# Linear attention, then six windowed-attention and gated feed-forward layers

A Trainium2 kernel in raw Bass, and a series of changes to it. Each change is traced through the code, then its result is given.

`layers` walks 96 steps, one per 128-row block and layer, and every compute engine runs its own `step(n, u)` stream in which work on blocks `n + 3` down to `n - 3` overlaps. The tensor engine projects, scores, transposes and multiplies into the PSUM regions `r0`, `r1` and `r2`, which `slots(u)` names `a`, `b` and `c`, and into `pm` for the narrow results. ScalarE copies, squares, exponentiates and applies Gelu; VectorE turns, masks, normalises and finds inverse roots by Newton steps in `root`; Pool adds, folds, scales and subtracts the row maximum. Counting semaphores order all of this: each producer adds to a named count, and each consumer waits for a value computed from `n`. Most buffers exist once or twice, so a count must also show that the old contents have been read.

## The inputs

The reference program's inputs, by name, type and shape:

~~~text
L0_attn_X: float32 [2, 1024, 128]
L0_attn_Wq: float32 [128, 128]
L0_attn_Wv: float32 [128, 128]
L0_attn_q_norm_w: float32 [16, 8]
L0_attn_v_norm_w: float32 [16, 8]
L0_ffn_Wqkv: float32 [6, 128, 3072]
L0_ffn_q_scale: float32 [6, 64]
L0_ffn_k_scale: float32 [6, 64]
L0_ffn_Wo: float32 [6, 1024, 128]
L0_ffn_ln_g: float32 [6, 128]
L0_ffn_ln_b: float32 [6, 128]
L0_ffn_W1: float32 [6, 128, 682]
L0_ffn_b1: float32 [6, 682]
L0_ffn_W2: float32 [6, 341, 128]
L0_ffn_b2: float32 [6, 128]
~~~

## The kernel

This version passes the check below. Parts that the changes do not touch are left out, as marked.

~~~python
from contextlib import ExitStack
import concourse.bass as bass
from concourse import mybir
ALU = mybir.AluOpType
ACT = mybir.ActivationFunctionType
AX = mybir.AxisListType
F32 = mybir.dt.float32
I32 = mybir.dt.int32
P = 128
LAYERS = 6
BATCH, SEQ = 2, 1024
BPB = SEQ // P
NB = BATCH * BPB
STEPS = LAYERS * NB
HEADS, DH = 16, 64
INNER = HEADS * DH
FT = INNER // P
WIN = 32
NW = P // WIN
FF = 341
FFT = [(0, 128), (128, 128), (256, FF - 256)]
LH, LD = 16, 8
SPREADS = 16 * 2 * (NW + 1)
MASKED = -4e37
SCORE_SCALE = 8.0
ROOTS = 2 * HEADS + 1
NEWTON = 3
ROOT_OPS = 3 + 3 * NEWTON
GUESS = float(0x5f3759df - 2 ** 22 - 2 ** 30)
def bcast(ap, axis, count):
    wide = ap.unsqueeze(axis)
    shape = list(wide.shape)
    shape[axis] = count
    return wide.broadcast_to(shape)
def build(nc, x_in, wqv_in, lin_w_in, wqkv_in, scales_in, wo_in, w1_in, b1_in, w2_in, cols_in,
          square_in, head_in, window_in, rope_in, out):
    with ExitStack() as ctx:
        def sb(name, shape, stack=ctx):
            return stack.enter_context(nc.sbuf_tensor(name, shape, F32))
        def sem(name, stack=ctx):
            return stack.enter_context(nc.semaphore(name))
        x1 = sb("x1", [P, NB, P])
        xT = sb("xT", [P, NB * P])
        square = sb("square", [P, 4, P])
        eps = sb("eps", [P, 2])
        ident, mean_w, causal, head_blocks = (square[:, k, :] for k in range(4))
        linear_attention(nc, ctx, x_in, wqv_in, lin_w_in, square_in, head_in, x1, xT, square, eps)
        layers(nc, ctx, wqkv_in, scales_in, wo_in, w1_in, b1_in, w2_in, cols_in, window_in, rope_in,
               xT, ident, mean_w, eps)
        last_norm(nc, ctx, x1, xT, ident, eps, out)
class Norm:
    def __init__(self, nc, ctx, tag, eps):
        self.eps = eps
        def sb(name, shape):
            return ctx.enter_context(nc.sbuf_tensor(f"{tag}_{name}", shape, F32))
        def sem(name):
            return ctx.enter_context(nc.semaphore(f"{tag}_{name}"))
        self.sq, self.mean, self.var = sb("sq", [P, NB, P]), sb("mean", [P, NB]), sb("var", [P, NB])
        self.std, self.rstd = sb("std", [P, NB]), sb("rstd", [P, NB])
        self.summed, self.meaned, self.centered = sem("summed"), sem("meaned"), sem("centered")
        self.squared, self.varsum, self.rooted = sem("squared"), sem("varsum"), sem("rooted")
        self.inverted, self.done = sem("inverted"), sem("done")
# ... lines 63 to 74 left out
    def scalar(self, act, k, dst):
        act.wait_ge(self.centered, k)
        act.activation(self.sq[:, :, :], dst, ACT.Square).then_inc(self.squared, 1)
        act.wait_ge(self.varsum, k)
        act.activation(self.std[:, :], self.var[:, :], ACT.Sqrt, scale=1.0 / P, bias=self.eps)\
           .then_inc(self.rooted, 1)
def linear_attention(nc, outer, x_in, wqv_in, lin_w_in, square_in, head_in, x1, xT, square, eps):
    ident, _, causal, head_blocks = (square[:, k, :] for k in range(4))
    HALF = NB // 2
    NH2 = 2 * LH
    with ExitStack() as ctx:
        def sb(name, shape):
            return ctx.enter_context(nc.sbuf_tensor(name, shape, F32))
        def sem(name):
            return ctx.enter_context(nc.semaphore(name))
# ... lines 90 to 109 left out
        ps = ctx.enter_context(nc.psum_tensor("ps_lin", [P, 4096], F32))
# ... lines 111 to 123 left out
        x1_summed, xT_done, eps_set = sem("x1_summed"), sem("xT_done"), sem("eps_set")
        norm = Norm(nc, ctx, "ln", eps[:, 0:1])
        block = ctx.enter_context(nc.Block())
        @block.sync
        def _(sp):
            sp.dma_start(x[:, :, :], x_in.rearrange("(n p) d -> p n d", p=P)).then_inc(x_loaded, 16)
            sp.dma_start(square[:, :, :], square_in).then_inc(c_loaded, 16)
            sp.dma_start(head_of[:, :], head_in).then_inc(c_loaded, 16)
            sp.dma_start(wqv[:, :], wqv_in).then_inc(w_loaded, 16)
            sp.dma_start(lin_w[:, :], lin_w_in.partition_broadcast(P)).then_inc(w_loaded, 16)
        @block.tensor
        def _(pe):
# ... lines 136 to 153 left out
            def score(n, u):
                pe.wait_ge(staged, n + 1)
                pe.wait_ge(heads_cut, n + 1)
                for g in range(4):
                    last = pe.matmul(psa[:, g * 512:(g + 1) * 512], k_feat[:, u, :],
                                     q_heads[:, u, 4 * g:4 * g + 4, :], start=True, stop=True)
                last.then_inc(scored, 1)
            def outputs(n, u):
                pe.wait_ge(state_kept, n + 1)
                pe.matmul(ps_out, q_feat[:, u, :], state[:, :], start=True, stop=False,
                          skip_group_check=True)
                for h in range(LH):
                    v = qv[:, bass.ds(n, 1), P + LD * h:P + LD * (h + 1)]
                    last = pe.matmul(ps_out[:, LD * h:LD * (h + 1)], scores[:, u, h, :], v,
                                     start=False, stop=(h == LH - 1), skip_group_check=True)
                last.then_inc(out_done, 1)
                pe.matmul(ps_state, k_tok[:, u, :], qv[:, bass.ds(n, 1), P:2 * P], start=True, stop=True)\
                  .then_inc(state_done, 1)
            score(0, 0)
            def pair(i, last=False):
                for u in range(2):
                    pe.wait_ge(causal_cut, i + u + 1)
                    if last and u:
                        pe.wait_ge(out_copied, NB - 1)
                    else:
                        score(i + u + 1, 1 - u)
                    outputs(i + u, u)
# ... lines 181 to 188 left out
        def _(act):
# ... lines 190 to 193 left out
            for g, src in enumerate((psb, psa)):
# ... lines 195 to 197 left out
                act.wait_ge(qv_summed, g + 1)
                act.activation(qvstd[:, :], qvss[:, :], ACT.Sqrt, scale=1.0 / LD, bias=eps[:, 1:2])\
                   .then_inc(qv_rooted, 1)
            act.wait_ge(qsT_done, 1)
            act.activation(qT[:, :], psa, ACT.Copy).then_inc(qsT_copied, 1)
            def stage(n, u):
                act.activation(k_feat[:, u, :], xnT[:, bass.ds(n * P, P)], ACT.Copy)
                act.activation(q_feat[:, u, :], qT[:, bass.ds(n * P, P)], ACT.Copy)
                act.activation(k_tok[:, u, :], xn[:, bass.ds(n, 1), :].rearrange("p a d -> p (a d)"), ACT.Copy)\
                   .then_inc(staged, 1)
# ... lines 208 to 211 left out
            def pair(i, last=False):
                for u in range(2):
                    n = i + u
                    act.wait_ge(out_done, n + 1)
                    act.activation(o[:, bass.ds(n, 1), :].rearrange("p a d -> p (a d)"), ps_out, ACT.Copy)\
                       .then_inc(out_copied, 1)
                    if not last:
                        act.wait_ge(state_done, n + 1)
                        stage(n + 2, u)
# ... lines 221 to 228 left out
        def _(dve):
# ... lines 230 to 242 left out
            def cut_heads(n, u):
                src = qT[:, bass.ds(n * P, P)]
                dve.tensor_tensor(q_heads[:, u, :, :], bcast(src, 1, LH), bcast(head_of[:, :], 2, P),
                                  ALU.mult).then_inc(heads_cut, 1)
            dve.wait_ge(qsT_copied, 1)
            cut_heads(0, 0)
            def step(n, u, last=False):
                if not last:
                    cut_heads(n + 1, 1 - u)
                dve.wait_ge(scored, n + 1)
                dve.tensor_tensor(scores[:, u, :, :], psa.rearrange("p (h q) -> p h q", h=LH),
                                  bcast(causal, 1, LH), ALU.mult).then_inc(causal_cut, 1)
                dve.wait_ge(state_done, n + 1)
                dve.tensor_tensor(delta[:, :], ps_state, head_blocks, ALU.mult).then_inc(delta_cut, 1)
                dve.wait_ge(delta_cut, n + 1)
            for b in range(BATCH):
                base = b * BPB
                dve.memset(state[:, :], 0.0).then_inc(state_kept, 1)
                def pair(i, last_of_row=False, last=False):
                    for u in range(2):
                        n = i + u
                        step(n, u, last=last and u == 1)
                        if not (last_of_row and u == 1):
                            dve.wait_ge(state_kept, n + 1)
                            dve.tensor_tensor(state[:, :], state[:, :], delta[:, :], ALU.add)\
                               .then_inc(state_kept, 1)
# ... lines 269 to 278 left out
        def _(pool):
            pool.memset(eps[:, 0:1], 1e-5).then_inc(eps_set, 1)
            pool.memset(eps[:, 1:2], 1e-8).then_inc(eps_set, 1)
            pool.wait_ge(w_loaded, 32)
            for g in range(2):
                pool.wait_ge(qv_scaled, g + 1)
                part = qv[:, g * HALF:(g + 1) * HALF, :]
                pool.tensor_tensor(part, part, bcast(lin_w[:, :], 1, HALF), ALU.mult).then_inc(qv_weighted, 1)
def layers(nc, outer, wqkv_in, scales_in, wo_in, w1_in, b1_in, w2_in, cols_in, window_in, rope_in,
           xT, ident, mean_w, eps):
    with ExitStack() as ctx:
        def sb(name, shape):
            return ctx.enter_context(nc.sbuf_tensor(name, shape, F32))
        def sem(name):
            return ctx.enter_context(nc.semaphore(name))
        def psum(name):
            return ctx.enter_context(nc.psum_tensor(name, [P, 1024], F32))
# ... lines 296 to 311 left out
        root = sb("root", [P, ROOTS])
        warm = sb("warm", [P, 1])
        rot = sb("rot", [P, 2, 2, HEADS, 2, DH // 2])
        rot_sin = sb("rot_sin", [P, 2, HEADS, 2, DH // 2])
# ... lines 316 to 336 left out
        names = (
            "tables_loaded wqkv_loaded wo_loaded w1_loaded w2_loaded v_spread "
            "q_proj k_proj v_proj qT_done kT_done scores_done pT_done vwin_free attnT_done wo_done "
            "mean_done var_done rstd_spread up_done down_done "
            "staged1 carried1 qT_copied kT_copied q_squared k_squared v_copied exped pT_copied attnT_copied "
            "xc_squared gelued warmed "
            "cleared tabled q_turned k_turned q_summed k_summed refined "
            "masked maxed summed inverted normed residual1 shifted2 carried2 centered hatted "
            "xn2_ready gated x_ready "
            "cleared_pool max_taken q_folded k_folded q_added q_scaled k_added k_scaled"
        ).split()
        S = {name: sem(name) for name in names}
        block = ctx.enter_context(nc.Block())
        AHEAD, BEHIND = 2, 3
        def runs(n):
            return not isinstance(n, int) or 0 <= n < STEPS
        def slots(u):
            return (r0, r1, r2) if u == 0 else (r0, r2, r1)
        def run(eng, step):
            for n in range(-AHEAD, 4):
                step(n, n % 2)
            with eng.Fori(2, STEPS // 2 - 1) as j:
                step(2 * j, 0)
                step(2 * j + 1, 1)
            for n in range(STEPS - 2, STEPS + BEHIND):
                step(n, n % 2)
        def slot(n):
            return xT[:, bass.ds((n % NB) * P, P)]
        @block.sync
        def _(sp):
# ... lines 367 to 372 left out
            def load_wqkv(layer):
                sp.dma_start(wqkv[:, bass.ds(layer % 2, 1), :], wqkv_in[bass.ds(layer, 1), :, :]
                             .rearrange("a p n -> p a n")).then_inc(S["wqkv_loaded"], 16)
            def load_wo(layer):
                sp.dma_start(wo[:, :, :], wo_in[bass.ds(layer, 1), :, :]
                             .rearrange("a (f p) n -> p (a f) n", p=P)).then_inc(S["wo_loaded"], 16)
            def load_w1(layer):
                sp.dma_start(w1[:, :], w1_in[bass.ds(layer, 1), :, :].rearrange("a p n -> p (a n)"))\
                  .then_inc(S["w1_loaded"], 16)
            def load_w2(layer):
                for t, (at, rows) in enumerate(FFT):
                    sp.dma_start(w2[0:rows, t, :], w2_in[bass.ds(layer, 1), at:at + rows, :]
                                 .rearrange("a p n -> p (a n)")).then_inc(S["w2_loaded"], 16)
            def spread_v(n, u):
                turn = n + 1 if isinstance(n, int) else sp.snap(n + 1)
                sp.wait_ge(S["v_copied"], turn)
                sp.wait_ge(S["vwin_free"], turn)
# ... lines 390 to 426 left out
        def _(pe):
            def project(n, u, k, dst, done):
                pe.wait_ge(S["staged1"], n + 1)
                pe.wait_ge(S["wqkv_loaded"], 16 * (n // NB + 1))
                for c in range(2):
                    w = wqkv[:, bass.ds((n // NB) % 2, 1), k * INNER + c * 512:k * INNER + (c + 1) * 512]
                    last = pe.matmul(dst[:, c * 512:(c + 1) * 512], xs1[:, u, 0:P],
                                     w.rearrange("p a n -> p (a n)"), start=True, stop=True)
                last.then_inc(S[done], 1)
            def transpose_all(dst, src, done):
                for f in range(FT):
                    last = pe.transpose(dst[:, f * P:(f + 1) * P], src[:, f * P:(f + 1) * P], ident)
                last.then_inc(S[done], 1)
            def score(n, u, dst):
                pe.wait_ge(S["qT_copied"], n + 1)
                pe.wait_ge(S["kT_copied"], n + 1)
                for f in range(FT):
                    for w in range(NW):
                        rows = slice(WIN * w, WIN * (w + 1))
                        last = pe.matmul(dst[rows, f * P:(f + 1) * P], qT[:, f, rows],
                                         kT[:, u, f, :, WIN * w:WIN * (w + 2)], start=True, stop=True)
                last.then_inc(S["scores_done"], 1)
            def attend(n, dst):
                pe.wait_ge(S["pT_copied"], n + 1)
                pe.wait_ge(S["v_spread"], SPREADS * (n + 1))
                for f in range(FT):
                    for w in range(NW):
                        rows = slice(WIN * w, WIN * (w + 1))
                        last = pe.matmul(dst[rows, f * P:(f + 1) * P], pT[:, f, rows], vwin[:, w, :, f, :],
                                         start=True, stop=True)
                last.then_inc(S["vwin_free"], 1)
            def out_project(n):
                pe.wait_ge(S["attnT_copied"], n + 1)
                pe.wait_ge(S["wo_loaded"], 16 * (n // NB + 1))
                for f in range(FT):
                    last = pe.matmul(pm[:, 512:512 + P], wo[:, f, :], attnT[:, f, :], start=(f == 0),
                                     stop=(f == FT - 1))
                last.then_inc(S["wo_done"], 1)
            def ff_mean(n):
                pe.wait_ge(S["residual1"], n + 1)
                pe.matmul(pm[:, 512:512 + P], mean_w, xs2[:, 0:P], start=True, stop=True).then_inc(S["mean_done"], 1)
            def ff_var(n):
                pe.wait_ge(S["xc_squared"], n + 1)
                if runs(n - 2):
                    pe.wait_ge(S["x_ready"], NB + n - 1)
                pe.matmul(pm[:, 0:P], xcsq[:, :], mean_w, start=True, stop=True)\
                  .then_inc(S["var_done"], 1)
            def spread_rstd(n):
                pe.wait_ge(S["refined"], ROOT_OPS * (n + 4))
                pe.matmul(pm[:, 0:P], root[:, 2 * HEADS:ROOTS].broadcast_to([P, P]), ident,
                          start=True, stop=True).then_inc(S["rstd_spread"], 1)
            def ff_up(n, dst):
                pe.wait_ge(S["xn2_ready"], n + 1)
                pe.wait_ge(S["w1_loaded"], 16 * (n // NB + 1))
                for half in range(2):
                    for t, (at, rows) in enumerate(FFT):
                        last = pe.matmul(dst[0:rows, 512 * half + t * P:512 * half + (t + 1) * P],
                                         w1[:, half * FF + at:half * FF + at + rows], xn2[:, :],
                                         start=True, stop=True)
                last.then_inc(S["up_done"], 1)
            def ff_down(n):
                pe.wait_ge(S["gated"], 3 * (n + 1))
                if runs(n + 1):
                    pe.wait_ge(S["hatted"], n + 2)
                pe.wait_ge(S["w2_loaded"], 48 * (n // NB + 1))
                for t, (at, rows) in enumerate(FFT):
                    last = pe.matmul(pm[:, 0:P], w2[0:rows, t, :], hid[0:rows, t, :], start=(t == 0),
                                     stop=(t == 2))
                last.then_inc(S["down_done"], 1)
            def step(n, u):
                a, b, c = slots(u)
                if runs(n):
                    if isinstance(n, int) and n == 0:
                        pe.wait_ge(S["k_turned"], 3 * 2)
                    score(n, u, c)
                if runs(n - 3):
                    if not runs(n):
                        pe.wait_ge(S["gated"], 3 * (n - 3))
                    ff_up(n - 3, a)
                if runs(n - 1):
                    out_project(n - 1)
                if runs(n + 2):
                    project(n + 2, u, 1, b, "k_proj")
                    if isinstance(n, int) and n == -1:
                        pe.wait_ge(S["q_turned"], 3)
                    if runs(n - 3):
                        pe.wait_ge(S["gated"], 3 * (n - 2))
                    project(n + 2, u, 0, a, "q_proj")
                if runs(n + 1):
                    if runs(n):
                        pe.wait_ge(S["masked"], n + 1)
                    else:
                        pe.wait_ge(S["k_turned"], 3)
                    project(n + 1, 1 - u, 2, c, "v_proj")
                if runs(n - 2):
                    spread_rstd(n - 2)
                if runs(n):
                    pe.wait_ge(S["exped"], n + 1)
                    if runs(n + 2):
                        pe.wait_ge(S["k_turned"], 3 * (n + 3))
                    transpose_all(b, probs[:, :, :].rearrange("p h k -> p (h k)"), "pT_done")
                if runs(n + 1):
                    pe.wait_ge(S["q_scaled"], n + 2)
                    pe.wait_ge(S["v_copied"], n + 2)
                    transpose_all(c, rot[:, 1 - u, 0, :, :, :].rearrange("p h a d -> p (h a d)"), "qT_done")
                if runs(n):
                    attend(n, b)
                if runs(n + 1):
                    if runs(n + 2):
                        pe.wait_ge(S["q_turned"], 3 * (n + 3))
                    elif runs(n - 3):
                        pe.wait_ge(S["gated"], 3 * (n - 2))
                    pe.wait_ge(S["k_scaled"], n + 2)
                    transpose_all(a, rot[:, 1 - u, 1, :, :, :].rearrange("p h a d -> p (h a d)"), "kT_done")
                if runs(n - 1):
                    ff_mean(n - 1)
                if runs(n - 3):
                    ff_down(n - 3)
                if runs(n):
                    pe.wait_ge(S["normed"], n + 1)
                    if runs(n + 1):
                        pe.wait_ge(S["qT_copied"], n + 2)
                    transpose_all(c, attn[:, :, :].rearrange("p h d -> p (h d)"), "attnT_done")
                if runs(n - 1):
                    ff_var(n - 1)
            run(pe, step)
        @block.scalar
        def _(act):
            def stage(n, u):
                act.wait_ge(S["x_ready"], n + 1)
                if not (isinstance(n, int) and n == 0):
                    act.wait_ge(S["carried1"], n)
                x = slot(n)
                act.activation(xs1[0:64, u, 0:P], x[0:64, :], ACT.Copy)
                act.activation(xs1[64:P, u, 1:P + 1], x[64:P, :], ACT.Copy)
                act.activation(xs1[64:P, u, 0:1], carry1[64:P, bass.ds(n % BPB, 1)], ACT.Copy)\
                   .then_inc(S["staged1"], 1)
                act.activation(carry1[64:P, bass.ds(n % BPB + 1, 1)],
                               xT[64:P, bass.ds((n % NB) * P + P - 1, 1)], ACT.Copy).then_inc(S["carried1"], 1)
            def copy_k(n, u, src):
                act.wait_ge(S["kT_done"], n + 1)
                src = src[:, :].rearrange("p (f t) -> p f t", f=FT)
                for s in range(2):
                    rows = slice(64 * s, 64 * s + 64)
                    act.activation(kT[rows, 1 - u, :, s, 0:WIN], src[rows, :, P - WIN:P], ACT.Copy)
                    last = act.activation(kT[rows, u, :, s, WIN:WIN + P], src[rows, :, :], ACT.Copy)
                last.then_inc(S["kT_copied"], 1)
            def square(n, k, src, proj, summed, done):
                act.wait_ge(S[proj], n + 1)
                if not (isinstance(n, int) and n == 0):
                    act.wait_ge(S[summed], n)
                act.activation(squares[:, k, :], src[:, :], ACT.Square).then_inc(S[done], 1)
            def copy_v(n, u, src):
                act.wait_ge(S["v_proj"], n + 1)
                if not (isinstance(n, int) and n == 0):
                    act.wait_ge(S["v_spread"], SPREADS * n)
                act.activation(vtok[:, u, :, :, :].rearrange("p s f d -> p f s d"),
                               src[:, :].rearrange("p (f s d) -> p f s d", f=FT, s=2), ACT.Copy)\
                   .then_inc(S["v_copied"], 1)
            def exp(n):
                act.wait_ge(S["max_taken"], n + 1)
                act.activation(probs[:, :, :], sm[:, :, :], ACT.Exp, scale=SCORE_SCALE)\
                   .then_inc(S["exped"], 1)
            def copy_out(src, dst, waits, done, n):
                act.wait_ge(S[waits], n + 1)
                act.activation(dst[:, :, :].rearrange("p f t -> p (f t)"), src[:, :], ACT.Copy)\
                   .then_inc(S[done], 1)
            def ff_square(n):
                act.wait_ge(S["centered"], n + 1)
                act.activation(xcsq[:, :], xc[:, :], ACT.Square).then_inc(S["xc_squared"], 1)
            def ff_gelu(n, src):
                act.wait_ge(S["up_done"], n + 1)
                for t, (at, rows) in enumerate(FFT):
                    last = act.activation(gate[0:rows, t, :], src[0:rows, 512 + t * P:512 + (t + 1) * P],
                                          ACT.Gelu, bias=b1[0:rows, t, bass.ds(2 * (n // NB) + 1, 1)])
                last.then_inc(S["gelued"], 1)
            def step(n, u):
                a, b, c = slots(u)
                if runs(n - 3):
                    if not (isinstance(n, int) and n == 3):
                        act.wait_ge(S["warmed"], n - 3)
                    act.activation(warm[:, :], eps[:, 0:1], ACT.Gelu).then_inc(S["warmed"], 1)
                    ff_gelu(n - 3, a)
                if runs(n):
                    exp(n)
                if runs(n + 2):
                    square(n + 2, 1, b, "k_proj", "k_summed", "k_squared")
                    square(n + 2, 0, a, "q_proj", "q_summed", "q_squared")
                if runs(n + 1):
                    copy_v(n + 1, 1 - u, c)
                if runs(n):
                    copy_out(b, pT, "pT_done", "pT_copied", n)
                if runs(n + 1):
                    copy_out(c, qT, "qT_done", "qT_copied", n + 1)
                    copy_k(n + 1, 1 - u, a)
                if runs(n - 1):
                    ff_square(n - 1)
                if runs(n + 3):
                    stage(n + 3, 1 - u)
                if runs(n):
                    copy_out(c, attnT, "attnT_done", "attnT_copied", n)
            act.wait_ge(S["tables_loaded"], 7 * 16)
            act.wait_ge(S["cleared_pool"], 3)
            act.wait_ge(S["cleared"], 1)
            stage(0, 0)
            run(act, step)
        @block.vector
        def _(dve):
            def tables(entry, layer, parity):
                dve.tensor_tensor(table[:, bass.ds(parity * BPB + entry, 1), :, :]
                                  .rearrange("p a k d -> p (a k d)"),
                                  rope[:, bass.ds(entry, 1), :, :].rearrange("p a k d -> p (a k d)"),
                                  scales[:, bass.ds(layer, 1), :, :].rearrange("p a k d -> p (a k d)"),
                                  ALU.mult).then_inc(S["tabled"], 1)
            def turn(n, u, k, src, squared, turned, added):
                dve.wait_ge(S[squared], n + 1)
                if not (isinstance(n, int) and n == 0):
                    dve.wait_ge(S[added], n)
                entry = ((n // NB) % 2) * BPB + n % BPB
                cos = table[:, bass.ds(entry, 1), 2 * k, :].rearrange("p a d -> p (a d)")
                v = src[:, :].rearrange("p (h a d) -> p h a d", h=HEADS, a=2)
                dve.tensor_tensor(rot[:, u, k, :, :, :].rearrange("p h a d -> p h (a d)"),
                                  src[:, :].rearrange("p (h d) -> p h d", h=HEADS),
                                  bcast(cos, 1, HEADS), ALU.mult).then_inc(S[turned], 1)
                for a in range(2):
                    sin = table[:, bass.ds(entry, 1), 2 * k + 1, 32 * a:32 * a + 32]\
                        .rearrange("p a d -> p (a d)")
                    dve.tensor_tensor(rot_sin[:, k, :, a, :], v[:, :, 1 - a, :], bcast(sin, 1, HEADS),
                                      ALU.mult).then_inc(S[turned], 1)
            def norm_square(n, k, folded, summed):
                dve.wait_ge(S[folded], n + 1)
                dve.tensor_reduce(ss[:, k, :], squares[:, k, :].rearrange("p (h a d) -> p h a d", h=HEADS, a=2)
                                  [:, :, 0, :], AX.X, ALU.add).then_inc(S[summed], 1)
            def find_roots(n):
                before = ROOT_OPS * (n + 1)
                if runs(n + 1):
                    dve.wait_ge(S["q_summed"], n + 2)
                    dve.wait_ge(S["k_summed"], n + 2)
                    dve.tensor_scalar(minus_half[:, 0:2 * HEADS], ss[:, :, :].rearrange("p k h -> p (k h)"),
                                      1e-24, -0.5, ALU.max, ALU.mult)\
                       .then_inc(S["refined"], 1 if runs(n - 2) else 2)
                if runs(n - 2):
                    dve.wait_ge(S["var_done"], n - 1)
                    dve.tensor_scalar(minus_half[:, 2 * HEADS:ROOTS], pm[:, 0:1], 1e-5, -0.5, ALU.add, ALU.mult)\
                       .then_inc(S["refined"], 1 if runs(n + 1) else 2)
                dve.wait_ge(S["refined"], before + 2)
                if runs(n):
                    dve.wait_ge(S["k_scaled"], n + 1)
                if runs(n - 3):
                    dve.wait_ge(S["rstd_spread"], n - 2)
                dve.tensor_scalar(root[:, :].bitcast(I32), minus_half[:, :].bitcast(I32), -0.5, GUESS,
                                  ALU.mult, ALU.add).then_inc(S["refined"], 1)
                for i in range(NEWTON):
                    dve.wait_ge(S["refined"], before + 3 + 3 * i)
                    dve.tensor_tensor(root_t[:, :], minus_half[:, :], root[:, :], ALU.mult)\
                       .then_inc(S["refined"], 1)
                    dve.wait_ge(S["refined"], before + 4 + 3 * i)
                    dve.tensor_tensor(root_t[:, :], root_t[:, :], root[:, :], ALU.mult)\
                       .then_inc(S["refined"], 1)
                    dve.wait_ge(S["refined"], before + 5 + 3 * i)
                    dve.scalar_tensor_tensor(out=root[:, :], in0=root_t[:, :], scalar=1.5, in1=root[:, :],
                                             op0=ALU.add, op1=ALU.mult).then_inc(S["refined"], 1)
            def mask(n, u, src):
                dve.wait_ge(S["scores_done"], n + 1)
                m = window[:, bass.ds((n // 2) % 4, 1), :].rearrange("p a k -> p (a k)") if u == 0 \
                    else window[:, 1, :]
                dve.tensor_tensor(sm[:, :, :], src[:, :].rearrange("p (h k) -> p h k", h=HEADS),
                                  bcast(m, 1, HEADS), ALU.add).then_inc(S["masked"], 1)
                dve.wait_ge(S["masked"], n + 1)
                dve.tensor_reduce(rowmax[:, :], sm[:, :, :], AX.X, ALU.max).then_inc(S["maxed"], 1)
            def sums(n):
                dve.wait_ge(S["exped"], n + 1)
                dve.tensor_reduce(rowsum[:, :], probs[:, :, :], AX.X, ALU.add).then_inc(S["summed"], 1)
                dve.wait_ge(S["summed"], n + 1)
                dve.reciprocal(rinv[:, :], rowsum[:, :]).then_inc(S["inverted"], 1)
            def normalise(n, src):
                dve.wait_ge(S["vwin_free"], n + 2)
                dve.wait_ge(S["inverted"], n + 1)
                dve.tensor_tensor(attn[:, :, :], src[:, :].rearrange("p (h d) -> p h d", h=HEADS),
                                  bcast(rinv[:, :], 2, DH), ALU.mult).then_inc(S["normed"], 1)
            def residual1(n):
# ... lines 708 to 710 left out
                dve.tensor_tensor(xs2[64:P, 1:P + 1], y[64:P, :], x[64:P, :], ALU.add).then_inc(S["shifted2"], 1)
                if not (isinstance(n, int) and n == 0):
                    dve.wait_ge(S["carried2"], n)
                dve.tensor_copy(xs2[64:P, 0:1], carry2[64:P, bass.ds(n % BPB, 1)])
                dve.wait_ge(S["shifted2"], n + 1)
                dve.tensor_tensor(x, y, x, ALU.add).then_inc(S["residual1"], 1)
                dve.tensor_copy(carry2[64:P, bass.ds(n % BPB + 1, 1)], xs2[64:P, P:P + 1])\
                   .then_inc(S["carried2"], 1)
            def center(n):
                dve.wait_ge(S["mean_done"], n + 1)
                dve.tensor_tensor(xc[:, :], xs2[:, 0:P], pm[:, 512:512 + P], ALU.subtract)\
                   .then_inc(S["centered"], 1)
            def ff_norm(n):
                dve.wait_ge(S["rstd_spread"], n + 1)
                dve.tensor_tensor(xhat[:, :], xc[:, :], pm[:, 0:P], ALU.mult).then_inc(S["hatted"], 1)
                dve.wait_ge(S["hatted"], n + 1)
                layer = n // NB
                dve.tensor_scalar(xn2[:, :], xhat[:, :], cols[:, 0, bass.ds(layer, 1)],
                                  cols[:, 1, bass.ds(layer, 1)], ALU.mult, ALU.add)\
                   .then_inc(S["xn2_ready"], 1)
            def ff_gate(n, src):
                dve.wait_ge(S["gelued"], n + 1)
                for t, (at, rows) in enumerate(FFT):
                    dve.scalar_tensor_tensor(out=hid[0:rows, t, :], in0=src[0:rows, t * P:(t + 1) * P],
                                             scalar=b1[0:rows, t, bass.ds(2 * (n // NB), 1)],
                                             in1=gate[0:rows, t, :], op0=ALU.add, op1=ALU.mult)\
                       .then_inc(S["gated"], 1)
            def residual2(n):
                dve.wait_ge(S["down_done"], n + 1)
                dve.wait_ge(S["residual1"], n + 1)
                dve.scalar_tensor_tensor(out=slot(n), in0=pm[:, 0:P], scalar=cols[:, 2, bass.ds(n // NB, 1)],
                                         in1=slot(n), op0=ALU.add, op1=ALU.add).then_inc(S["x_ready"], 1)
            def step(n, u):
                a, b, c = slots(u)
                if runs(n):
                    mask(n, u, c)
                if runs(n - 3):
                    ff_gate(n - 3, a)
                if runs(n + 1) or runs(n - 2):
                    find_roots(n)
                if u == 0 and runs(n) and not (isinstance(n, int) and n >= STEPS - 2):
                    tables((n // 2) % BPB, (n // NB + 1) % LAYERS, (n // NB + 1) % 2)
                if runs(n - 1):
                    residual1(n - 1)
                if runs(n + 2):
                    if u == 0:
                        dve.wait_ge(S["tabled"], BPB + n // 2 + 1)
                    turn(n + 2, u, 1, b, "k_squared", "k_turned", "k_added")
                    turn(n + 2, u, 0, a, "q_squared", "q_turned", "q_added")
                if runs(n - 2):
                    ff_norm(n - 2)
                if runs(n):
                    sums(n)
                if runs(n + 2):
                    norm_square(n + 2, 1, "k_folded", "k_summed")
                if runs(n):
                    normalise(n, b)
                if runs(n - 1):
                    center(n - 1)
                if runs(n - 3):
                    residual2(n - 3)
                if runs(n + 2):
                    norm_square(n + 2, 0, "q_folded", "q_summed")
            dve.memset(minus_half[:, :], -0.5)
            dve.memset(carry1[:, :], 0.0).then_inc(S["cleared"], 1)
            dve.memset(carry2[:, :], 0.0).then_inc(S["x_ready"], NB)
            dve.wait_ge(S["tables_loaded"], 7 * 16)
            for entry in range(BPB):
                tables(entry, 0, 0)
            dve.wait_ge(S["tabled"], BPB)
            run(dve, step)
        @block.gpsimd
        def _(pool):
            pool.memset(kT[:, :, :, :, :], 0.0).then_inc(S["cleared_pool"], 1)
            pool.memset(vwin[:, :, :, :, :], 0.0).then_inc(S["vwin_free"], 1)
            pool.memset(vtok[:, :, :, :, :], 0.0).then_inc(S["cleared_pool"], 1)
            pool.memset(xs1[:, :, :], 0.0).then_inc(S["cleared_pool"], 1)
            def add(n, u, k, turned, added):
                pool.wait_ge(S[turned], 3 * (n + 1))
                r = rot[:, u, k, :, :, :].rearrange("p h a d -> p h (a d)")
                pool.tensor_tensor(r, r, rot_sin[:, k, :, :, :].rearrange("p h a d -> p h (a d)"), ALU.add)\
                    .then_inc(S[added], 1)
            def fold(n, k, squared, folded):
                pool.wait_ge(S[squared], n + 1)
                halves = squares[:, k, :].rearrange("p (h a d) -> p h a d", h=HEADS, a=2)
                pool.tensor_tensor(halves[:, :, 0, :], halves[:, :, 0, :], halves[:, :, 1, :], ALU.add)\
                    .then_inc(S[folded], 1)
            def scale(n, u, k, added, scaled):
                pool.wait_ge(S[added], n + 1)
                pool.wait_ge(S["refined"], ROOT_OPS * (n + 1))
                r = rot[:, u, k, :, :, :].rearrange("p h a d -> p h (a d)")
                pool.tensor_tensor(r, r, bcast(root[:, k * HEADS:(k + 1) * HEADS], 2, DH), ALU.mult).then_inc(S[scaled], 1)
            def take_max(n):
                pool.wait_ge(S["maxed"], n + 1)
                pool.tensor_tensor(sm[:, :, :], sm[:, :, :], bcast(rowmax[:, :], 2, 2 * WIN), ALU.subtract)\
                    .then_inc(S["max_taken"], 1)
            def step(n, u):
                if runs(n):
                    take_max(n)
                if runs(n + 1):
                    scale(n + 1, 1 - u, 0, "q_added", "q_scaled")
                    scale(n + 1, 1 - u, 1, "k_added", "k_scaled")
                if runs(n + 2):
                    fold(n + 2, 1, "k_squared", "k_folded")
                    fold(n + 2, 0, "q_squared", "q_folded")
                    add(n + 2, u, 1, "k_turned", "k_added")
                    add(n + 2, u, 0, "q_turned", "q_added")
            run(pool, step)
def last_norm(nc, outer, x1, xT, ident, eps, out):
    with ExitStack() as ctx:
        y = ctx.enter_context(nc.sbuf_tensor("y", [P, NB, P], F32))
        ps = ctx.enter_context(nc.psum_tensor("ps_last", [P, NB * P], F32))
        turned = ctx.enter_context(nc.semaphore("turned"))
        added = ctx.enter_context(nc.semaphore("added"))
        stored = ctx.enter_context(nc.semaphore("stored"))
        norm = Norm(nc, ctx, "ln_last", eps[:, 0:1])
        block = ctx.enter_context(nc.Block())
        @block.tensor
        def _(pe):
            for n in range(NB):
                last = pe.transpose(ps[:, n * P:(n + 1) * P], xT[:, n * P:(n + 1) * P], ident)
            last.then_inc(turned, 1)
        @block.scalar
        def _(act):
            norm.scalar(act, 1, y[:, :, :])
        @block.vector
        def _(dve):
            dve.wait_ge(turned, 1)
            norm.vector(dve, 1, ps[:, :].rearrange("p (n d) -> p n d", n=NB), y[:, :, :])
            dve.wait_ge(norm.done, 1)
            dve.tensor_tensor(y[:, :, :], y[:, :, :], x1[:, :, :], ALU.add).then_inc(added, 1)
        @block.sync
        def _(sp):
            sp.wait_ge(added, 1)
            sp.dma_start(out.rearrange("(n p) d -> p n d", p=P), y[:, :, :]).then_inc(stored, 16)
            sp.wait_ge(stored, 16)
def _constants(np):
# ... lines 848 to 850 left out
    blocks = (i[:, None] // LD == i[None, :] // LD).astype(float)
    square = np.stack([eye, np.full((P, P), 1.0 / P), causal, blocks], 1).astype(np.float32)
    head = (i[:, None] // LD == np.arange(LH)[None, :]).astype(np.float32)
    q = (i % WIN)[:, None]
# ... lines 855 to 863 left out
    power = (t - SEQ // 2) / np.float32(WIN // 2)
    scale = base[None, :] ** power[:, None]
    cos, sin = np.cos(freqs), np.sin(freqs)
    both = lambda a, b: np.concatenate([a, b], -1)
    parts = [both(cos * scale, cos * scale), both(-sin * scale, sin * scale),
             both(cos / scale, cos / scale), both(-sin / scale, sin / scale)]
    rope = np.stack(parts, 1).reshape(BPB, P, 4, DH).transpose(1, 0, 2, 3).astype(np.float32)
    return square, head, window, np.ascontiguousarray(rope)
def kernel(L0_attn_X, L0_attn_Wq, L0_attn_Wv, L0_attn_q_norm_w, L0_attn_v_norm_w, L0_ffn_Wqkv,
           L0_ffn_q_scale, L0_ffn_k_scale, L0_ffn_Wo, L0_ffn_ln_g, L0_ffn_ln_b, L0_ffn_W1, L0_ffn_b1,
# ... lines 874 to 877 left out
    a = np.asarray
    square, head, window, rope = _constants(np)
    qs, ks = a(L0_ffn_q_scale), a(L0_ffn_k_scale)
    laid = {
# ... lines 882 to 890 left out
        "cols": np.stack([a(L0_ffn_ln_g).T, a(L0_ffn_ln_b).T, a(L0_ffn_b2).T], 1),
        "square": square, "head": head, "window": window, "rope": rope,
    }
    laid = {f"in_{name}": np.ascontiguousarray(v) for name, v in laid.items()}
    nc = bacc.Bacc("TRN2", target_bir_lowering=False, num_devices=1)
    args = [nc.dram_tensor(name, v.shape, mybir.dt.from_np(v.dtype), kind="ExternalInput").ap()
            for name, v in laid.items()]
    out = nc.dram_tensor("out_x", (BATCH * SEQ, P), F32, kind="ExternalOutput").ap()
# ... lines 899 to 902 left out
~~~

## The check

Each version is built for the chip and then run in the instruction-level simulator with its race detector on. The run must end, and the outputs must be finite and agree with the reference within bounds. A version can fail by a data race (a PSUM bank conflict among them), a semaphore race, a deadlock, NaN or inf, wrong values, a read of memory that it has not written, or a refusal by the build. The simulator fills memory that was never written with NaN and refuses most reads of bytes that still belong to an earlier tile.

## Change 1, to the kernel above

~~~diff
--- before.py
+++ after.py
@@ -499,10 +499,6 @@
                     if isinstance(n, int) and n == 0:
                         pe.wait_ge(S["k_turned"], 3 * 2)
                     score(n, u, c)
-                if runs(n - 3):
-                    if not runs(n):
-                        pe.wait_ge(S["gated"], 3 * (n - 3))
-                    ff_up(n - 3, a)
                 if runs(n - 1):
                     out_project(n - 1)
                 if runs(n + 2):
@@ -520,6 +516,8 @@
                     project(n + 1, 1 - u, 2, c, "v_proj")
                 if runs(n - 2):
                     spread_rstd(n - 2)
+                if runs(n - 1):
+                    ff_mean(n - 1)
                 if runs(n):
                     pe.wait_ge(S["exped"], n + 1)
                     if runs(n + 2):
@@ -529,8 +527,6 @@
                     pe.wait_ge(S["q_scaled"], n + 2)
                     pe.wait_ge(S["v_copied"], n + 2)
                     transpose_all(c, rot[:, 1 - u, 0, :, :, :].rearrange("p h a d -> p (h a d)"), "qT_done")
-                if runs(n):
-                    attend(n, b)
                 if runs(n + 1):
                     if runs(n + 2):
                         pe.wait_ge(S["q_turned"], 3 * (n + 3))
@@ -538,10 +534,16 @@
                         pe.wait_ge(S["gated"], 3 * (n - 2))
                     pe.wait_ge(S["k_scaled"], n + 2)
                     transpose_all(a, rot[:, 1 - u, 1, :, :, :].rearrange("p h a d -> p (h a d)"), "kT_done")
-                if runs(n - 1):
-                    ff_mean(n - 1)
+                if runs(n):
+                    attend(n, b)
                 if runs(n - 3):
                     ff_down(n - 3)
+                if runs(n - 2):
+                    if runs(n + 1):
+                        pe.wait_ge(S["kT_copied"], n + 2)
+                    elif runs(n - 3):
+                        pe.wait_ge(S["gated"], 3 * (n - 2))
+                    ff_up(n - 2, a)
                 if runs(n):
                     pe.wait_ge(S["normed"], n + 1)
                     if runs(n + 1):
@@ -671,7 +673,7 @@
                        .then_inc(S["refined"], 1 if runs(n + 1) else 2)
                 dve.wait_ge(S["refined"], before + 2)
                 if runs(n):
-                    dve.wait_ge(S["k_scaled"], n + 1)
+                    dve.wait_ge(S["q_scaled"], n + 1)
                 if runs(n - 3):
                     dve.wait_ge(S["rstd_spread"], n - 2)
                 dve.tensor_scalar(root[:, :].bitcast(I32), minus_half[:, :].bitcast(I32), -0.5, GUESS,
@@ -742,12 +744,12 @@
                                          in1=slot(n), op0=ALU.add, op1=ALU.add).then_inc(S["x_ready"], 1)
             def step(n, u):
                 a, b, c = slots(u)
-                if runs(n):
-                    mask(n, u, c)
                 if runs(n - 3):
                     ff_gate(n - 3, a)
                 if runs(n + 1) or runs(n - 2):
                     find_roots(n)
+                if runs(n):
+                    mask(n, u, c)
                 if u == 0 and runs(n) and not (isinstance(n, int) and n >= STEPS - 2):
                     tables((n // 2) % BPB, (n // NB + 1) % LAYERS, (n // NB + 1) % 2)
                 if runs(n - 1):
@@ -759,14 +761,14 @@
                     turn(n + 2, u, 0, a, "q_squared", "q_turned", "q_added")
                 if runs(n - 2):
                     ff_norm(n - 2)
+                if runs(n - 1):
+                    center(n - 1)
                 if runs(n):
                     sums(n)
                 if runs(n + 2):
                     norm_square(n + 2, 1, "k_folded", "k_summed")
                 if runs(n):
                     normalise(n, b)
-                if runs(n - 1):
-                    center(n - 1)
                 if runs(n - 3):
                     residual2(n - 3)
                 if runs(n + 2):
@@ -805,11 +807,12 @@
                 pool.tensor_tensor(sm[:, :, :], sm[:, :, :], bcast(rowmax[:, :], 2, 2 * WIN), ALU.subtract)\
                     .then_inc(S["max_taken"], 1)
             def step(n, u):
+                if runs(n + 1):
+                    scale(n + 1, 1 - u, 1, "k_added", "k_scaled")
                 if runs(n):
                     take_max(n)
                 if runs(n + 1):
                     scale(n + 1, 1 - u, 0, "q_added", "q_scaled")
-                    scale(n + 1, 1 - u, 1, "k_added", "k_scaled")
                 if runs(n + 2):
                     fold(n + 2, 1, "k_squared", "k_folded")
                     fold(n + 2, 0, "q_squared", "q_folded")
~~~

This change moves `ff_up`, `ff_mean` and `attend` within the tensor step, reorders `mask`, `center` and the k `scale`, and makes `find_roots` wait on `q_scaled` instead of `k_scaled`. Two things are to be checked: whether every writer of region `a` waits until its previous contents have been read, and whether `q_scaled` at `n + 1` covers every Pool read of `root` before `find_roots` overwrites it.

Region `a` is `r0` for both parities and has three writers in step `n`. The q projection meets the `ff_up` result of block `n - 3`; it waits for `gated` at `3 * (n - 2)`, and `ff_gate` itself waits for `gelued`, so both readers are done. In step -1 it waits for `q_turned` 3. In steps 0 to 2 no such result exists, and `score` has waited for `kT_copied` at `n + 1`. The k transposes wait for `q_turned` at `3 * (n + 3)`, and `ff_up(n - 2, a)` waits for `kT_copied` at `n + 2`. Step 94 has no q projection, so its k transposes wait for `gated` 276; steps 95 to 97 have no k, so `ff_up` waits for `gated`. Every writer is covered.

Pool issues k `scale`, `take_max`, q `scale`. The Trainium skill's GPSIMD Engine Reference says a core starts an instruction after finishing its share of the previous one, and completion needs all eight cores. `q_scaled` at `n + 1` therefore covers both reads of `root`. The leading k `scale` needs `find_roots(n)`, which VectorE now runs before `mask(n)`, so no circle forms.

Verdict: it passes the check.

Result: the version passed the check.

## Change 2, on top of change 1

~~~diff
--- before.py
+++ after.py
@@ -604,15 +604,11 @@
                 last.then_inc(S["gelued"], 1)
             def step(n, u):
                 a, b, c = slots(u)
-                if runs(n - 3):
-                    if not (isinstance(n, int) and n == 3):
-                        act.wait_ge(S["warmed"], n - 3)
-                    act.activation(warm[:, :], eps[:, 0:1], ACT.Gelu).then_inc(S["warmed"], 1)
-                    ff_gelu(n - 3, a)
+                if runs(n + 2):
+                    square(n + 2, 1, b, "k_proj", "k_summed", "k_squared")
                 if runs(n):
                     exp(n)
                 if runs(n + 2):
-                    square(n + 2, 1, b, "k_proj", "k_summed", "k_squared")
                     square(n + 2, 0, a, "q_proj", "q_summed", "q_squared")
                 if runs(n + 1):
                     copy_v(n + 1, 1 - u, c)
@@ -620,11 +616,17 @@
                     copy_out(b, pT, "pT_done", "pT_copied", n)
                 if runs(n + 1):
                     copy_out(c, qT, "qT_done", "qT_copied", n + 1)
-                    copy_k(n + 1, 1 - u, a)
                 if runs(n - 1):
                     ff_square(n - 1)
+                if runs(n + 1):
+                    copy_k(n + 1, 1 - u, a)
                 if runs(n + 3):
                     stage(n + 3, 1 - u)
+                if runs(n - 2):
+                    if not (isinstance(n, int) and n == 2):
+                        act.wait_ge(S["warmed"], n - 2)
+                    act.activation(warm[:, :], eps[:, 0:1], ACT.Gelu).then_inc(S["warmed"], 1)
+                    ff_gelu(n - 2, a)
                 if runs(n):
                     copy_out(c, attnT, "attnT_done", "attnT_copied", n)
             act.wait_ge(S["tables_loaded"], 7 * 16)
@@ -807,12 +809,11 @@
                 pool.tensor_tensor(sm[:, :, :], sm[:, :, :], bcast(rowmax[:, :], 2, 2 * WIN), ALU.subtract)\
                     .then_inc(S["max_taken"], 1)
             def step(n, u):
-                if runs(n + 1):
-                    scale(n + 1, 1 - u, 1, "k_added", "k_scaled")
                 if runs(n):
                     take_max(n)
                 if runs(n + 1):
                     scale(n + 1, 1 - u, 0, "q_added", "q_scaled")
+                    scale(n + 1, 1 - u, 1, "k_added", "k_scaled")
                 if runs(n + 2):
                     fold(n + 2, 1, "k_squared", "k_folded")
                     fold(n + 2, 0, "q_squared", "q_folded")
~~~

This change moves `ff_gelu` late into the activation step as block `n - 2`, puts the k `square` before `exp` and `ff_square` before `copy_k`, and scales q before k on Pool. Two things are to be checked: whether `up_done` for `ff_gelu(n - 2, a)` can arrive before `attnT` is copied, and whether `find_roots`, waiting on `q_scaled`, overwrites `root` only after the k `scale` has read it.

`ff_up(n - 2, a)` stands in tensor step `n` before the `normed` wait and the `attn` transposes. It needs `kT_copied` at `n + 2`, from the `copy_k` issued earlier in the same activation step. The `ff_square(n - 1)` ahead of that copy needs `center(n - 1)`, whose `ff_mean(n - 1)` precedes the `probs` transposes. `xn2_ready` at `n - 1` follows `spread_rstd(n - 2)`, and `gated` at `3 * (n - 2)` uses the previous step's Gelu. `attnT_copied` at `n + 1` is first awaited by `out_project(n)` in step `n + 1`. So `up_done` arrives, and one `warm` write per step matches its wait.

Pool now issues q `scale` before k `scale`, so `q_scaled` alone leaves the k read open. Behind it Pool step `n - 1` issues `fold(n + 1, 0, ...)`; each Q7 core works in order, and VectorE awaits that `q_folded` before `find_roots(n)`. Block 95 has no later fold: `find_roots(95)` awaits `var_done` 94 from `ff_var(93)`, issued after the tensor engine waited for `k_scaled` 96. `root` is overwritten only after both reads.

Verdict: it passes the check.

Result: the version passed the check.

## Change 3, on top of change 2

~~~diff
--- before.py
+++ after.py
@@ -761,10 +761,10 @@
                         dve.wait_ge(S["tabled"], BPB + n // 2 + 1)
                     turn(n + 2, u, 1, b, "k_squared", "k_turned", "k_added")
                     turn(n + 2, u, 0, a, "q_squared", "q_turned", "q_added")
+                if runs(n - 1):
+                    center(n - 1)
                 if runs(n - 2):
                     ff_norm(n - 2)
-                if runs(n - 1):
-                    center(n - 1)
                 if runs(n):
                     sums(n)
                 if runs(n + 2):
@@ -809,11 +809,12 @@
                 pool.tensor_tensor(sm[:, :, :], sm[:, :, :], bcast(rowmax[:, :], 2, 2 * WIN), ALU.subtract)\
                     .then_inc(S["max_taken"], 1)
             def step(n, u):
+                if runs(n + 1):
+                    scale(n + 1, 1 - u, 1, "k_added", "k_scaled")
                 if runs(n):
                     take_max(n)
                 if runs(n + 1):
                     scale(n + 1, 1 - u, 0, "q_added", "q_scaled")
-                    scale(n + 1, 1 - u, 1, "k_added", "k_scaled")
                 if runs(n + 2):
                     fold(n + 2, 1, "k_squared", "k_folded")
                     fold(n + 2, 0, "q_squared", "q_folded")
~~~

This change calls `center(n - 1)` before `ff_norm(n - 2)` in the vector step and moves the k `scale` ahead of `take_max` on Pool. Two things are to be checked: whether `xc` still holds block `n - 2` when `ff_norm(n - 2)` reads it, and whether the k `scale` can get its `refined` and `k_added` counts without needing the `take_max` that now follows it.

`center` writes `xc[:, :]` and `ff_norm` reads `xc[:, :]`; neither indexes it by block. In step 2 VectorE now issues `center(1)`, which waits for `mean_done` 2, and then `ff_norm(0)`, whose only wait before its read is `rstd_spread` 1. In tensor step 2 `spread_rstd(0)` stands before `ff_mean(1)`, so that count is raised before `center(1)` can start and says nothing about its write.

The Trainium skill's VectorE: DVE Perf Modes page states that the DRAIN between two VectorE operations does not make a read after a write safe; a semaphore between them does. No wait on `centered` stands here, so the read of `xc` races with the write just issued. Where the write has landed, `xhat` for block 0 gets block 1's centred values times block 0's inverse root.

The k `scale` needs `k_added` at `n + 2`, from Pool step `n - 1`, and `refined` at `12 * (n + 2)`, from `find_roots(n)`, which precedes `mask(n)` and awaits `q_scaled` of Pool step `n - 1`. `take_max(n)` supplies neither, so that place holds. The failure is the read of `xc`.

Verdict: it fails with a data race.

Result: the version failed with a data race.

~~~text
RaceCondition: Single-core race (core 0)
READ(xc) without proper synchronization with prior op WRITE(xc) which is DVE instruction #209, but this READ is only synchronized with DVE instructions through #201.
Prior Instruction I-3041 : DVE TensorTensor wait:S[mean_done]>=2 out=[dt.float32@xc_set:[[128, 128], [1, 128]]] in=[dt.float32@xs2_set:[[129, 128], [1, 128]], dt.float32@pm_set+512:[[1024, 128], [1, 128]]] op=AluOpType.subtract  update:S[centered]++1
Current Instruction I-3043 : DVE TensorTensor wait:S[rstd_spread]>=1 out=[dt.float32@xhat_set:[[128, 128], [1, 128]]] in=[dt.float32@xc_set:[[128, 128], [1, 128]], dt.float32@pm_set:[[1024, 128], [1, 128]]] op=AluOpType.mult  update:S[hatted]++1
~~~
